# A change to a kernel

A Trainium2 kernel in Tile. Each change is traced through the code before it is run; then its result is given, and at the end why.

## The inputs

From the reference program:

~~~python
kernel_name = 'mk_xattn_ffn_d2_seqx_r8_ca89b7'
~~~

The reference program's inputs, by name, type and shape:

~~~text
x: float32 [64, 128, 128]
fside_BxSxS_0: float32 [64, 128, 128]
ctx_1024: float32 [64, 120, 128]
L0_xattn_Wq: float32 [128, 128]
L0_xattn_bq: float32 [128]
L0_xattn_Wk: float32 [128, 128]
L0_xattn_bk: float32 [128]
L0_xattn_Wv: float32 [128, 128]
L0_xattn_bv: float32 [128]
L0_xattn_Wp: float32 [128, 128]
L0_xattn_bp: float32 [128]
L0_ffn_wqkv: float32 [24, 128]
L0_ffn_w1: float32 [8, 704, 128]
L0_ffn_w2: float32 [8, 128, 352]
L1_xattn_W_q: float32 [128, 128]
L1_xattn_b_q: float32 [128]
L1_xattn_W_k: float32 [128, 128]
L1_xattn_b_k: float32 [128]
L1_xattn_W_v: float32 [128, 128]
L1_xattn_b_v: float32 [128]
L1_xattn_W_o: float32 [128, 128]
L1_xattn_b_o: float32 [128]
L1_ffn_Wg: float32 [8, 128]
L1_ffn_bg: float32 [8]
L1_ffn_W1: float32 [8, 64, 128]
L1_ffn_W2: float32 [8, 128, 64]
~~~

## The kernel

This version passes the check below.

~~~python
from contextlib import ExitStack
import concourse.bass as bass
import concourse.tile as tile
from concourse import mybir
from concourse.masks import make_identity
from concourse._compat import with_exitstack
F32 = mybir.dt.float32
AF = mybir.ActivationFunctionType
ALU = mybir.AluOpType
AX = mybir.AxisListType
PSUM = bass.MemoryType.PSUM
ET = mybir.EngineType
ORDERED = {ET.PE, ET.Activation, ET.DVE}
B = 64
GB = 4
NG = B // GB
S = 128
D = 128
H = 16
HD = 8
NV = 2
NS = 4
KF = 128
KC = 120
E = 8
F = 352
FCH = ((0, 128), (128, 128), (256, 96))
R = 64
EPS = 1e-5
SCALE = HD ** -0.5
BIG = 3.0e38
@with_exitstack
def transformer_kernel(ctx, tc, a, out):
    nc = tc.nc
    const = ctx.enter_context(tc.tile_pool(name="const", bufs=1))
    resid = ctx.enter_context(tc.tile_pool(name="resid", bufs=1))
    xg = []
    for g in range(NG):
        t = resid.tile([S, GB, D], F32, name=f"x_{g}", tag=f"x_{g}")
        xg.append(t)
    def load_x(g):
        nc.sync.dma_start(
            xg[g], a["x"][g * GB : (g + 1) * GB].rearrange("b p d -> p b d")
        )
    for g in range(4):
        load_x(g)
    ident = const.tile([128, 128], F32, name="ident")
    make_identity(nc, ident)
    eps = const.tile([128, 1], F32, name="eps")
    nc.vector.memset(eps, EPS)
    def load_const(name, shape, src):
        t = const.tile(shape, F32, name=f"c_{name}", tag=f"c_{name}")
        nc.sync.dma_start(t, src)
        return t
    def load_row(name, n):
        return load_const(name, [128, n], a[name].partition_broadcast(128))
    def attention_weights(p):
        return dict(
            wq=load_const(p + "wq", [D, NV, 128], a[p + "wq"]),
            wk=load_const(p + "wk", [D, NV, 128], a[p + "wk"]),
            wv=load_const(p + "wv", [D, D], a[p + "wv"]),
            wo=load_const(p + "wo", [D, D], a[p + "wo"]),
            bq=load_const(p + "bq", [128, NS], a[p + "bq"]),
            bk=load_const(p + "bk", [128, NV], a[p + "bk"]),
            bv=load_row(p + "bv", D),
            bo=load_row(p + "bo", D),
        )
    hmask = load_const("hmask", [128, 2], a["hmask"])
    l0 = attention_weights("a0_")
    stat = ctx.enter_context(tc.tile_pool(name="stat", bufs=4))
    rows = ctx.enter_context(tc.tile_pool(name="rows", bufs=2))
    class Norm:
        def __init__(self, n):
            self.mv = const.tile([S, B, 2], F32, name=f"mv_{n}", tag=f"mv_{n}")
            self.rstd = const.tile([S, B], F32, name=f"rstd_{n}", tag=f"rstd_{n}")
            self.n = n
        def stats(self, b):
            st = stat.tile([S, 6], F32, name="st", tag="st")
            nc.vector.bn_stats(st, xg[b // GB][:, b % GB, :])
            nc.vector.bn_aggr(self.mv[:, b, :], st)
        def roots(self, b0, b1):
            sd = stat.tile([S, B], F32, name="sd", tag="sd", bufs=2)
            nc.scalar.activation(
                sd[:, b0:b1], self.mv[:, b0:b1, 1], AF.Sqrt, bias=eps
            )
            nc.vector.reciprocal(self.rstd[:, b0:b1], sd[:, b0:b1])
        def transposed(self, g, pt, dst):
            for j in range(GB):
                b = g * GB + j
                xn = rows.tile([S, D], F32, name="xn", tag="xn", bufs=4)
                nc.vector.tensor_scalar(
                    xn, xg[g][:, j, :], self.mv[:, b, 0:1], self.rstd[:, b : b + 1],
                    ALU.subtract, ALU.mult,
                )
                nc.tensor.transpose(pt[:, j * S : (j + 1) * S], xn, ident)
            nc.scalar.copy(dst, pt)
    norms = [Norm(n) for n in range(4)]
    def attention(layer, w, norm, after, first):
        chunks = [(0, KF), (KF, KC)] if first else [(0, KC)]
        nc_ = len(chunks)
        nk = sum(n for _, n in chunks)
        n0 = chunks[0][1]
        with ExitStack() as es:
            keep = es.enter_context(tc.tile_pool(name=f"keep{layer}", bufs=1))
            work = es.enter_context(tc.tile_pool(name=f"work{layer}", bufs=2))
            ps_a = es.enter_context(tc.tile_pool(name=f"ps_a{layer}", bufs=3, space=PSUM))
            ps_b = es.enter_context(tc.tile_pool(name=f"ps_b{layer}", bufs=3, space=PSUM))
            ps_m = es.enter_context(tc.tile_pool(name=f"ps_m{layer}", bufs=2, space=PSUM))
            k2, vs, nm = [], [], []
            for s in range(2):
                k = keep.tile([128, NV, GB, nk], F32, name=f"k2_{s}", tag=f"k2_{s}")
                k2.append(k)
                cv = []
                for c, (_, n) in enumerate(chunks):
                    v = keep.tile([n, GB, H // 2, 2, 32], F32, name=f"v_{s}_{c}", tag=f"v_{s}_{c}")
                    if c == 0:
                        nc.gpsimd.memset(v, 0.0)
                        for i in range(2):
                            nc.gpsimd.memset(v[:, :, :, i, 16 * i + HD : 16 * i + HD + 1], 1.0)
                    cv.append(v)
                vs.append(cv)
                m = keep.tile([S, NS, 128], F32, name=f"nm_{s}", tag=f"nm_{s}")
                nc.gpsimd.memset(m, 0.0)
                nm.append(m)
            src, q4s, xnTs, ps_, pavs, pts, ots = {}, {}, {}, {}, {}, {}, {}
            def loads(g):
                s = g % 2
                n = KF if first else KC
                t = work.tile([D, GB, n], F32, name="kvT", tag="kvT")
                nc.sync.dma_start(t, a["fsideT" if first else "ctxT"][:, g * GB : (g + 1) * GB, :])
                src[g] = t
                if first:
                    for v in range(NV):
                        nc.sync.dma_start(
                            k2[s][:, v, :, KF:], a["ctx_k"][:, v, g * GB : (g + 1) * GB, :]
                        )
                    nc.sync.dma_start(
                        vs[s][1].rearrange("k b h i w -> k b (h i w)"),
                        a["ctx_v"][:, g * GB : (g + 1) * GB, :],
                    )
            def mtile():
                return ps_m.tile([128, 512], F32, name="ps_m", tag="ps_m")
            def prep_x(g):
                xnT = work.tile([D, GB * S], F32, name="xnT", tag="xnT", bufs=1)
                norm.transposed(g, mtile(), xnT)
                xnTs[g] = xnT
                q4s[g] = work.tile([128, GB, NS, S], F32, name="q4", tag="q4")
            def prep_q(g, v):
                pq = mtile()
                nc.tensor.matmul(pq, lhsT=w["wq"][:, v, :], rhs=xnTs[g], start=True, stop=True)
                for i in range(2):
                    s = 2 * v + i
                    nc.scalar.activation(
                        q4s[g][:, :, s, :], pq.rearrange("p (b q) -> p b q", b=GB),
                        AF.Identity, bias=w["bq"][:, s : s + 1], scale=hmask[:, i : i + 1],
                    )
            def prep_k(g, v):
                pk = mtile()
                nc.tensor.matmul(
                    pk[:, : GB * n0], lhsT=w["wk"][:, v, :],
                    rhs=src[g].rearrange("d b k -> d (b k)"), start=True, stop=True,
                )
                nc.scalar.activation(
                    k2[g % 2][:, v, :, 0:n0], pk[:, : GB * n0].rearrange("p (b k) -> p b k", b=GB),
                    AF.Identity, bias=w["bk"][:, v : v + 1],
                )
            def prep_v(g):
                kvT = src.pop(g)
                pv = mtile()
                for j in range(GB):
                    nc.tensor.matmul(
                        pv[:n0, j * D : (j + 1) * D], lhsT=kvT[:, j, :], rhs=w["wv"],
                        start=True, stop=True,
                    )
                pv5 = pv[:n0, :].rearrange("k (b h i d) -> k b h i d", b=GB, i=2, d=HD)
                bv5 = w["bv"][:n0, :].rearrange("k (h i d) -> k h i d", i=2, d=HD)
                for i in range(2):
                    nc.vector.tensor_tensor(
                        vs[g % 2][0][:, :, :, i, 16 * i : 16 * i + HD], pv5[:, :, :, i, :],
                        bv5[:, :, i, :].unsqueeze(1).to_broadcast([n0, GB, H // 2, HD]),
                        ALU.add,
                    )
                nc.gpsimd.tensor_tensor(
                    xg[g], xg[g], w["bo"].unsqueeze(1).to_broadcast([S, GB, D]), ALU.add
                )
            def prep(g, step):
                if step == 0:
                    prep_x(g)
                    prep_q(g, 0)
                elif step == 1:
                    prep_q(g, 1)
                    prep_k(g, 0)
                elif step == 2:
                    prep_k(g, 1)
                    prep_v(g)
            def max_bank(b, ra, v):
                g, j = divmod(b, GB)
                r = slice(32 * ra, 32 * ra + 32)
                slots = range(2 * v, 2 * v + 2) if first else range(NS)
                pa = ps_a.tile([S, len(slots), nk], F32, name="ps_a", tag="ps_a")
                def mm(u, s):
                    nc.tensor.matmul(
                        pa[:, u, :], lhsT=q4s[g][r, j, s, :], rhs=k2[g % 2][r, s // 2, j, :],
                        start=True, stop=True,
                    )
                half = len(slots) // 2
                parts = [
                    lambda p=p: [mm(u, s) for u, s in enumerate(slots) if u // half == p]
                    for p in range(2)
                ]
                def reduce():
                    nc.vector.tensor_reduce(
                        nm[b % 2][:, slots[0] : slots[-1] + 1, 32 * ra + 16], pa, AX.X, ALU.max,
                        negate=True,
                    )
                return parts, reduce
            def score_bank(b, ra, c):
                g, j = divmod(b, GB)
                k0, n = chunks[c]
                r = slice(32 * ra, 32 * ra + 32)
                pb = ps_b.tile([128, 512], F32, name="ps_b", tag="ps_b")
                def mm(v):
                    nc.tensor.matmul(
                        pb[:n, v * 256 : (v + 1) * 256],
                        lhsT=k2[g % 2][r, v, j, k0 : k0 + n],
                        rhs=q4s[g][r, j, 2 * v : 2 * v + 2, :].rearrange("p s q -> p (s q)"),
                        start=True, stop=True,
                    )
                def exp():
                    nc.scalar.activation(ps_[b][:n, c, ra, :], pb[:n], AF.Exp, scale=SCALE)
                return [lambda: mm(0), lambda: mm(1)], exp
            def round_(ba, bc, rnd):
                one, two = ((0, 2), (1, 3)) if rnd % 2 == 0 else ((1, 3), (0, 2))
                left = [max_bank(ba, ra, rnd // 2) for ra in one] if ba is not None else []
                right = [score_bank(bc, ra, rnd // 2) for ra in two] if bc is not None else []
                banks = [x for pair in zip(left, right) for x in pair] if left and right else left + right
                for u in range(2):
                    for parts, _ in banks:
                        parts[u]()
                for _, after_ in banks:
                    after_()
            def shift(b):
                g, j = divmod(b, GB)
                pm = mtile()
                for s in range(NS):
                    nc.tensor.transpose(pm[:, s * S : (s + 1) * S], nm[b % 2][:, s, :], ident)
                q = q4s[g][:, j, :, :].rearrange("p s q -> p (s q)")
                nc.vector.tensor_tensor(q, q, pm, ALU.add)
            def values(b, v):
                g, j = divmod(b, GB)
                if v == 0:
                    pavs[b] = mtile()
                pav = pavs[b]
                p = ps_[b]
                for i in range(2):
                    for c, (_, n) in enumerate(chunks):
                        for ra in range(4):
                            nc.tensor.matmul(
                                pav[32 * ra : 32 * ra + 32, v * S : (v + 1) * S],
                                lhsT=vs[g % 2][c][:, j, 4 * v + ra, i, :],
                                rhs=p[:n, c, ra, (2 * v + i) * S : (2 * v + i + 1) * S],
                                start=(i == 0 and c == 0), stop=(i == 1 and c == nc_ - 1),
                            )
            def out1(b):
                ov = rows.tile([128, NV * S], F32, name="ov", tag="ov")
                nc.scalar.copy(ov, pavs.pop(b)[:, : NV * S])
                ots[b] = ov
            def out2(b):
                ov = ots.pop(b)
                pt = mtile()
                for v in range(NV):
                    nc.tensor.transpose(pt[:, v * 128 : (v + 1) * 128], ov[:, v * S : (v + 1) * S], ident)
                pt = pt[:, : NV * 128].rearrange("q (h w) -> q h w", w=16)
                rs = stat.tile([S, H], F32, name="rs", tag="rs")
                nc.vector.reciprocal(rs, pt[:, :, HD])
                o = rows.tile([S, H, HD], F32, name="o", tag="o")
                nc.vector.tensor_tensor(
                    o, pt[:, :, 0:HD], rs.unsqueeze(2).to_broadcast([S, H, HD]), ALU.mult
                )
                pts[b] = o
            def out3(b):
                po = ps_m.tile([128, 2, D], F32, name="ps_o", tag="ps_m")
                nc.tensor.transpose(po[:, 0, :], pts[b].rearrange("q h d -> q (h d)"), ident)
                oT = rows.tile([D, S], F32, name="oT", tag="oT")
                nc.scalar.copy(oT, po[:, 0, :])
                pts[b] = po, oT
            def out4(b):
                g, j = divmod(b, GB)
                po, oT = pts.pop(b)
                nc.tensor.matmul(po[:, 1, :], lhsT=oT, rhs=w["wo"], start=True, stop=True)
                xr = xg[g][:, j, :]
                nc.vector.tensor_tensor(xr, xr, po[:, 1, :], ALU.add)
                after.stats(b)
            loads(0)
            yield
            for step in range(3):
                prep(0, step)
            nr = 4 if first else 2
            for it in range(B + 2):
                ba = it if it < B else None
                bc = it - 1 if 0 <= it - 1 < B else None
                bd = it - 2 if it >= 2 else None
                if bc is not None:
                    ps_[bc] = work.tile([128, nc_, 4, 512], F32, name="p", tag="p")
                def outs(k):
                    if bd is not None:
                        (out1, out2, out3, out4)[k](bd)
                if bd is not None:
                    values(bd, 0)
                    values(bd, 1)
                outs(0)
                if it % GB == 1 and it // GB + 1 < NG:
                    loads(it // GB + 1)
                for rnd in range(nr):
                    round_(ba, bc, rnd)
                    if nr == 4:
                        outs(rnd + 1) if rnd < 3 else None
                    else:
                        outs(rnd + 1)
                if ba is not None and it % GB and it // GB + 1 < NG:
                    prep(it // GB + 1, it % GB - 1)
                if nr == 2:
                    outs(3)
                if ba is not None:
                    shift(ba)
                ps_.pop(it - 2, None)
                yield
    def best(lg, n, pool):
        def tl(name, w=E):
            return pool.tile([S, n, w], F32, name=name, tag=name)
        def wide(x):
            return x.to_broadcast([S, n, E])
        order_b = order[:, 0:E].unsqueeze(1).to_broadcast([S, n, E])
        def first_at(l, m, name):
            eq = tl("eq")
            nc.vector.tensor_tensor(eq, l, wide(m), ALU.is_equal)
            nc.vector.tensor_tensor(eq, eq, order_b, ALU.mult)
            at = tl("at", 1)
            nc.vector.tensor_reduce(at, eq, AX.X, ALU.max)
            one = tl(name)
            nc.vector.tensor_tensor(one, order_b, wide(at), ALU.is_equal)
            return one
        m1, m2 = tl("m1", 1), tl("m2", 1)
        nc.vector.tensor_reduce(m1, lg, AX.X, ALU.max)
        one1 = first_at(lg, m1, "one1")
        cap = tl("cap")
        nc.vector.tensor_scalar(cap, one1, -BIG, BIG / 2.0, ALU.mult, ALU.add)
        rest = tl("rest")
        nc.vector.tensor_tensor(rest, lg, cap, ALU.min)
        nc.vector.tensor_reduce(m2, rest, AX.X, ALU.max)
        one2 = first_at(rest, m2, "one2")
        e2 = tl("e2", 1)
        nc.vector.tensor_tensor(e2, m2, m1, ALU.subtract)
        nc.scalar.activation(e2, e2, AF.Exp)
        s1, s2 = tl("s1", 1), tl("s2", 1)
        nc.vector.tensor_scalar(s1, e2, 1.0, None, ALU.add)
        nc.vector.reciprocal(s1, s1)
        nc.vector.tensor_tensor(s2, e2, s1, ALU.mult)
        nc.vector.tensor_tensor(one1, one1, wide(s1), ALU.mult)
        nc.vector.tensor_tensor(one2, one2, wide(s2), ALU.mult)
        return one1, one2
    order = const.tile([128, E], F32, name="order")
    for e in range(E):
        nc.vector.memset(order[:, e : e + 1], float(E - e))
    steps = attention(0, l0, norms[0], norms[1], True)
    next(steps)
    for b in range(4 * GB):
        norms[0].stats(b)
    norms[0].roots(0, 4 * GB)
    next(steps)
    for g in range(4, NG):
        load_x(g)
    l1 = attention_weights("a1_")
    w1 = load_const("w1T", [D, E, 2 * F], a["w1T"])
    w2 = const.tile([128, E, 3, D], F32, name="w2")
    for c, (f0, n) in enumerate(FCH):
        nc.sync.dma_start(
            w2[:n, :, c, :], a["w2T"][:, f0 : f0 + n, :].rearrange("e p d -> p e d")
        )
    wr0 = load_const("wqkvT", [D, 3 * E], a["wqkvT"])
    wr1 = load_const("wgT", [D, E], a["wgT"])
    bg = load_row("bg", E)
    lw1 = load_const("lw1T", [D, E * R], a["lw1T"])
    lw2 = load_const("lw2T", [128, 4, D], a["lw2T"].rearrange("(c p) d -> p c d", p=128))
    for b in range(4 * GB, B):
        norms[0].stats(b)
    norms[0].roots(4 * GB, B)
    with tc.manual_schedule(engines=ORDERED):
        for _ in steps:
            pass
    QT = 16
    gates = const.tile([S, B, E], F32, name="gates")
    def gated(x, g, po, e):
        for j in range(GB):
            b = g * GB + j
            nc.vector.scalar_tensor_tensor(
                x[:, j, :], po[:, j, :], gates[:, b, e : e + 1], x[:, j, :], ALU.mult, ALU.add
            )
    def routed(layer, norm, nlog, wr, xnTs, ps, to_logits):
        norm.roots(0, B)
        lt = []
        with tc.tile_pool(name=f"route{layer}", bufs=2) as rp:
            for q0 in range(0, B, QT):
                lg = rp.tile([S, QT, nlog], F32, name="lg", tag="lg")
                for g in range(q0 // GB, (q0 + QT) // GB):
                    norm.transposed(g, ps.tile([128, 512], F32, name="ps_x", tag="ps_x"), xnTs[g])
                    pl = ps.tile([S, GB, nlog], F32, name="ps_l", tag="ps_l")
                    for j in range(GB):
                        nc.tensor.matmul(
                            pl[:, j, :], lhsT=xnTs[g][:, j * S : (j + 1) * S], rhs=wr,
                            start=True, stop=True,
                        )
                    nc.vector.tensor_copy(lg[:, g * GB - q0 : g * GB - q0 + GB, :], pl)
                one1, one2 = best(to_logits(lg, rp), QT, rp)
                gt = gates[:, q0 : q0 + QT, :]
                nc.vector.tensor_tensor(gt, one1, one2, ALU.add)
    def logits0(mix, rp):
        n = QT
        q = mix[:, :, 0:E].unsqueeze(3).to_broadcast([S, n, E, E])
        k = mix[:, :, E : 2 * E].unsqueeze(2).to_broadcast([S, n, E, E])
        v = mix[:, :, 2 * E : 3 * E].unsqueeze(2).to_broadcast([S, n, E, E])
        p = rp.tile([S, n, E, E], F32, name="pp", tag="pp")
        r1 = rp.tile([S, n, E], F32, name="r1", tag="r1")
        r2 = rp.tile([S, n, E], F32, name="r2", tag="r2")
        nc.vector.tensor_tensor(p, q, k, ALU.mult)
        nc.vector.tensor_reduce(r1, p, AX.X, ALU.max)
        nc.vector.tensor_tensor(p, p, r1.unsqueeze(3).to_broadcast([S, n, E, E]), ALU.subtract)
        nc.scalar.activation(p, p, AF.Exp)
        nc.vector.tensor_reduce(r1, p, AX.X, ALU.add)
        nc.vector.tensor_tensor(p, p, v, ALU.mult)
        nc.vector.tensor_reduce(r2, p, AX.X, ALU.add)
        nc.vector.reciprocal(r1, r1)
        nc.vector.tensor_tensor(r2, r2, r1, ALU.mult)
        return r2
    def logits1(lg, rp):
        nc.vector.tensor_tensor(lg, lg, bg.unsqueeze(1).to_broadcast([S, QT, E]), ALU.add)
        return lg
    def transposed_tiles(pool):
        made = []
        for g in range(NG):
            t = pool.tile([D, GB * S], F32, name=f"xnT_{g}", tag=f"xnT_{g}")
            made.append(t)
        return made
    with ExitStack() as es:
        keep = es.enter_context(tc.tile_pool(name="keepf0", bufs=1))
        work = es.enter_context(tc.tile_pool(name="workf0", bufs=2))
        xnTs = transposed_tiles(keep)
        with tc.tile_pool(name="ps_r0", bufs=2, space=PSUM) as ps:
            routed(0, norms[1], 3 * E, wr0, xnTs, ps, logits0)
        ps_h = es.enter_context(tc.tile_pool(name="ps_h", bufs=3, space=PSUM))
        ps_o = es.enter_context(tc.tile_pool(name="ps_of0", bufs=2, space=PSUM))
        def hidden(g, e):
            hT = work.tile([128, 3, GB * S], F32, name="hT", tag="hT")
            for c, (f0, n) in enumerate(FCH):
                pa = ps_h.tile([128, 512], F32, name="pa", tag="pa")
                nc.tensor.matmul(pa[:n], lhsT=w1[:, e, f0 : f0 + n], rhs=xnTs[g], start=True, stop=True)
                pg = ps_h.tile([128, 512], F32, name="pg", tag="pg")
                nc.tensor.matmul(
                    pg[:n], lhsT=w1[:, e, F + f0 : F + f0 + n], rhs=xnTs[g], start=True, stop=True
                )
                sa = work.tile([128, GB * S], F32, name="sa", tag="sa", bufs=3)
                nc.scalar.activation(sa[:n], pa[:n], AF.Silu)
                nc.vector.tensor_tensor(hT[:n, c, :], sa[:n], pg[:n], ALU.mult)
            return hT
        def project(g, e, hT):
            po = ps_o.tile([S, GB, D], F32, name="po", tag="po")
            for j in range(GB):
                for c, (_, n) in enumerate(FCH):
                    nc.tensor.matmul(
                        po[:, j, :], lhsT=hT[:n, c, j * S : (j + 1) * S], rhs=w2[:n, e, c, :],
                        start=(c == 0), stop=(c == 2),
                    )
            gated(xg[g], g, po, e)
            if e == E - 1:
                for j in range(GB):
                    norms[2].stats(g * GB + j)
        pending = None
        for g in range(NG):
            for e in range(E):
                hT = hidden(g, e)
                if pending is not None:
                    project(*pending)
                pending = (g, e, hT)
        project(*pending)
    steps = attention(1, l1, norms[2], norms[3], False)
    next(steps)
    norms[2].roots(0, B)
    with tc.manual_schedule(engines=ORDERED):
        for _ in steps:
            pass
    with ExitStack() as es:
        keep = es.enter_context(tc.tile_pool(name="keepf1", bufs=1))
        work = es.enter_context(tc.tile_pool(name="workf1", bufs=2))
        xnTs = transposed_tiles(keep)
        with tc.tile_pool(name="ps_r1", bufs=2, space=PSUM) as ps:
            routed(1, norms[3], E, wr1, xnTs, ps, logits1)
        nc.vector.tensor_scalar(gates, gates, 2.0, None, ALU.mult)
        ps_h = es.enter_context(tc.tile_pool(name="ps_h1", bufs=3, space=PSUM))
        ps_o = es.enter_context(tc.tile_pool(name="ps_of1", bufs=4, space=PSUM))
        def lowrank(g):
            hT = work.tile([128, 4, GB * S], F32, name="hT", tag="hT")
            for c in range(4):
                ph = ps_h.tile([128, 512], F32, name="ph", tag="ph")
                nc.tensor.matmul(
                    ph, lhsT=lw1[:, c * 128 : (c + 1) * 128], rhs=xnTs[g], start=True, stop=True
                )
                nc.scalar.activation(hT[:, c, :], ph, AF.Gelu)
            return hT
        def finish(g, hT):
            for e in range(E):
                r = slice(R * (e % 2), R * (e % 2) + R)
                po = ps_o.tile([S, GB, D], F32, name="po", tag="po")
                for j in range(GB):
                    nc.tensor.matmul(
                        po[:, j, :], lhsT=hT[r, e // 2, j * S : (j + 1) * S], rhs=lw2[r, e // 2, :],
                        start=True, stop=True,
                    )
                gated(xg[g], g, po, e)
            nc.sync.dma_start(out[g * GB : (g + 1) * GB].rearrange("b p d -> p b d"), xg[g])
        pending = None
        for g in range(NG):
            hT = lowrank(g)
            if pending is not None:
                finish(*pending)
            pending = (g, hT)
        finish(*pending)
def _laid_out(inp):
    import numpy as np
    A = {k: np.asarray(v) for k, v in inp.items()}
    def padded_w(w):
        p = np.zeros((w.shape[0], NV, 4, 32), np.float32)
        p[..., : 2 * HD] = w.reshape(-1, NV, 4, 2 * HD)
        return p.reshape(-1, NV, 128)
    def slots_b(b):
        p = np.zeros((4, 32, NV, 2), np.float32)
        for i in range(2):
            p[:, i * HD : (i + 1) * HD, :, i] = b.reshape(NV, 4, 2, HD)[:, :, i].transpose(1, 2, 0)
        return p.reshape(128, NS)
    def keys_b(b):
        p = padded_w(b.reshape(1, D)).reshape(NV, 4, 32).copy()
        p[:, :, 2 * HD] = 1.0
        return p.reshape(NV, 128).T
    o = {"x": A["x"]}
    o["fsideT"] = A["fside_BxSxS_0"].transpose(2, 0, 1)
    c = A["ctx_1024"]
    o["ctxT"] = c.transpose(2, 0, 1)
    k = padded_w(c.reshape(B * KC, D)).reshape(B, KC, NV, 4, 32).copy()
    k[..., 2 * HD] = 1.0
    o["ctx_k"] = k.reshape(B, KC, NV, 128).transpose(3, 2, 0, 1)
    v = np.zeros((B, KC, H // 2, 2, 32), np.float32)
    for i in range(2):
        v[:, :, :, i, 16 * i : 16 * i + HD] = c.reshape(B, KC, H // 2, 2, HD)[:, :, :, i]
        v[:, :, :, i, 16 * i + HD] = 1.0
    o["ctx_v"] = v.reshape(B, KC, H * 32).transpose(1, 0, 2)
    m = np.zeros((4, 32, 2), np.float32)
    for i in range(2):
        m[:, i * HD : (i + 1) * HD, i] = 1.0
    o["hmask"] = m.reshape(128, 2)
    for p, l, names, tr in (
        ("a0_", "L0_xattn_", ("Wq", "bq", "Wk", "bk", "Wv", "bv", "Wp", "bp"), False),
        ("a1_", "L1_xattn_", ("W_q", "b_q", "W_k", "b_k", "W_v", "b_v", "W_o", "b_o"), True),
    ):
        wq, bq, wk, bk, wv, bv, wo, bo = (A[l + n] for n in names)
        if tr:
            wq, wk, wv, wo = wq.T, wk.T, wv.T, wo.T
        o[p + "wq"], o[p + "wk"] = padded_w(wq), padded_w(wk)
        o[p + "bq"], o[p + "bk"] = slots_b(bq), keys_b(bk)
        o[p + "wv"], o[p + "bv"] = wv, bv
        o[p + "wo"], o[p + "bo"] = wo, bo
    o["wqkvT"] = A["L0_ffn_wqkv"].T
    o["w1T"] = A["L0_ffn_w1"].transpose(2, 0, 1)
    o["w2T"] = A["L0_ffn_w2"].transpose(0, 2, 1)
    o["wgT"] = A["L1_ffn_Wg"].T
    o["bg"] = A["L1_ffn_bg"]
    o["lw1T"] = A["L1_ffn_W1"].transpose(2, 0, 1).reshape(D, E * R)
    o["lw2T"] = A["L1_ffn_W2"].transpose(0, 2, 1).reshape(E * R, D)
    return {k: np.ascontiguousarray(v) for k, v in o.items()}
def kernel(**inputs):
    import concourse.bacc as _bacc
    from concourse.bass_utils import run_bass_kernel_spmd as _run
    nc = _bacc.Bacc("TRN2", target_bir_lowering=False, num_devices=1)
    arrays, args = {}, {}
    for name, v in _laid_out(inputs).items():
        arrays[f"in_{name}"] = v
        args[name] = nc.dram_tensor(
            f"in_{name}", v.shape, mybir.dt.from_np(v.dtype), kind="ExternalInput"
        ).ap()
    out = nc.dram_tensor("out_x", (B, S, D), F32, kind="ExternalOutput").ap()
    with tile.TileContext(nc) as tc:
        transformer_kernel(tc, args, out)
    r = _run(nc, [arrays], core_ids=[0])
    return r.results[0]["out_x"]
~~~

## The check

Each version is built for the chip and then run in the instruction-level simulator with its race detector on. The run must end, and the outputs must be finite and agree with the reference within bounds. A version can fail by a data race, a semaphore race, a deadlock, NaN or inf, wrong values, a read of memory that it has not written, or a refusal by the build. The simulator fills memory that was never written with NaN and refuses most reads of bytes that still belong to an earlier tile. Tile gives a tile its slot at its first write; tiles of one tag take their slots in the order in which the code first writes them, while other ready work may be reordered; a deadlock over slots is found when the kernel is built.

## Change 1, to the kernel above

~~~diff
--- before.py
+++ after.py
@@ -5,6 +5,7 @@
 from concourse.masks import make_identity
 from concourse._compat import with_exitstack
 F32 = mybir.dt.float32
+I32 = mybir.dt.int32
 AF = mybir.ActivationFunctionType
 ALU = mybir.AluOpType
 AX = mybir.AxisListType
@@ -24,7 +25,10 @@
 KC = 120
 E = 8
 F = 352
-FCH = ((0, 128), (128, 128), (256, 96))
+NF = 3
+TT = 256
+CAP = B * S + TT
+NTL = (2 * B * S + E * (TT - 1)) // TT
 R = 64
 EPS = 1e-5
 SCALE = HD ** -0.5
@@ -84,16 +88,19 @@
                 sd[:, b0:b1], self.mv[:, b0:b1, 1], AF.Sqrt, bias=eps
             )
             nc.vector.reciprocal(self.rstd[:, b0:b1], sd[:, b0:b1])
-        def transposed(self, g, pt, dst):
+        def transposed(self, g, pt, dst, pool=rows, bufs=4):
+            made = []
             for j in range(GB):
                 b = g * GB + j
-                xn = rows.tile([S, D], F32, name="xn", tag="xn", bufs=4)
+                xn = pool.tile([S, D], F32, name="xn", tag="xn", bufs=bufs)
+                made.append(xn)
                 nc.vector.tensor_scalar(
                     xn, xg[g][:, j, :], self.mv[:, b, 0:1], self.rstd[:, b : b + 1],
                     ALU.subtract, ALU.mult,
                 )
                 nc.tensor.transpose(pt[:, j * S : (j + 1) * S], xn, ident)
             nc.scalar.copy(dst, pt)
+            return made
     norms = [Norm(n) for n in range(4)]
     def attention(layer, w, norm, after, first):
         chunks = [(0, KF), (KF, KC)] if first else [(0, KC)]
@@ -356,9 +363,7 @@
         nc.vector.tensor_scalar(s1, e2, 1.0, None, ALU.add)
         nc.vector.reciprocal(s1, s1)
         nc.vector.tensor_tensor(s2, e2, s1, ALU.mult)
-        nc.vector.tensor_tensor(one1, one1, wide(s1), ALU.mult)
-        nc.vector.tensor_tensor(one2, one2, wide(s2), ALU.mult)
-        return one1, one2
+        return one1, one2, s1, s2
     order = const.tile([128, E], F32, name="order")
     for e in range(E):
         nc.vector.memset(order[:, e : e + 1], float(E - e))
@@ -371,16 +376,15 @@
     for g in range(4, NG):
         load_x(g)
     l1 = attention_weights("a1_")
-    w1 = load_const("w1T", [D, E, 2 * F], a["w1T"])
-    w2 = const.tile([128, E, 3, D], F32, name="w2")
-    for c, (f0, n) in enumerate(FCH):
-        nc.sync.dma_start(
-            w2[:n, :, c, :], a["w2T"][:, f0 : f0 + n, :].rearrange("e p d -> p e d")
-        )
     wr0 = load_const("wqkvT", [D, 3 * E], a["wqkvT"])
     wr1 = load_const("wgT", [D, E], a["wgT"])
     bg = load_row("bg", E)
     lw1 = load_const("lw1T", [D, E * R], a["lw1T"])
+    upper = load_const("upper", [128, 128], a["upper"])
+    ones = load_const("ones", [128, 128], a["ones"])
+    steps256 = load_row("steps256", CAP // TT)
+    tiles = load_const("tiles", [1, NTL], a["tiles"])
+    first_row = load_row("first_row", E)
     lw2 = load_const("lw2T", [128, 4, D], a["lw2T"].rearrange("(c p) d -> p c d", p=128))
     for b in range(4 * GB, B):
         norms[0].stats(b)
@@ -389,31 +393,6 @@
         for _ in steps:
             pass
     QT = 16
-    gates = const.tile([S, B, E], F32, name="gates")
-    def gated(x, g, po, e):
-        for j in range(GB):
-            b = g * GB + j
-            nc.vector.scalar_tensor_tensor(
-                x[:, j, :], po[:, j, :], gates[:, b, e : e + 1], x[:, j, :], ALU.mult, ALU.add
-            )
-    def routed(layer, norm, nlog, wr, xnTs, ps, to_logits):
-        norm.roots(0, B)
-        lt = []
-        with tc.tile_pool(name=f"route{layer}", bufs=2) as rp:
-            for q0 in range(0, B, QT):
-                lg = rp.tile([S, QT, nlog], F32, name="lg", tag="lg")
-                for g in range(q0 // GB, (q0 + QT) // GB):
-                    norm.transposed(g, ps.tile([128, 512], F32, name="ps_x", tag="ps_x"), xnTs[g])
-                    pl = ps.tile([S, GB, nlog], F32, name="ps_l", tag="ps_l")
-                    for j in range(GB):
-                        nc.tensor.matmul(
-                            pl[:, j, :], lhsT=xnTs[g][:, j * S : (j + 1) * S], rhs=wr,
-                            start=True, stop=True,
-                        )
-                    nc.vector.tensor_copy(lg[:, g * GB - q0 : g * GB - q0 + GB, :], pl)
-                one1, one2 = best(to_logits(lg, rp), QT, rp)
-                gt = gates[:, q0 : q0 + QT, :]
-                nc.vector.tensor_tensor(gt, one1, one2, ALU.add)
     def logits0(mix, rp):
         n = QT
         q = mix[:, :, 0:E].unsqueeze(3).to_broadcast([S, n, E, E])
@@ -435,53 +414,216 @@
     def logits1(lg, rp):
         nc.vector.tensor_tensor(lg, lg, bg.unsqueeze(1).to_broadcast([S, QT, E]), ALU.add)
         return lg
-    def transposed_tiles(pool):
-        made = []
-        for g in range(NG):
-            t = pool.tile([D, GB * S], F32, name=f"xnT_{g}", tag=f"xnT_{g}")
-            made.append(t)
-        return made
+    def routed(layer, norm, nlog, wr, ps, to_logits, xnT_of, chosen, pool=rows, bufs=4):
+        norm.roots(0, B)
+        with tc.tile_pool(name=f"route{layer}", bufs=2) as rp:
+            for q0 in range(0, B, QT):
+                lg = rp.tile([S, QT, nlog], F32, name="lg", tag="lg")
+                made = []
+                for g in range(q0 // GB, (q0 + QT) // GB):
+                    xnT = xnT_of(g)
+                    made += norm.transposed(
+                        g, ps.tile([128, 512], F32, name="ps_x", tag="ps_x"), xnT, pool, bufs
+                    )
+                    pl = ps.tile([S, GB, nlog], F32, name="ps_l", tag="ps_l")
+                    for j in range(GB):
+                        nc.tensor.matmul(
+                            pl[:, j, :], lhsT=xnT[:, j * S : (j + 1) * S], rhs=wr,
+                            start=True, stop=True,
+                        )
+                    nc.vector.tensor_copy(lg[:, g * GB - q0 : g * GB - q0 + GB, :], pl)
+                chosen(q0, made, *best(to_logits(lg, rp), QT, rp), rp)
     with ExitStack() as es:
         keep = es.enter_context(tc.tile_pool(name="keepf0", bufs=1))
         work = es.enter_context(tc.tile_pool(name="workf0", bufs=2))
-        xnTs = transposed_tiles(keep)
+        hbm = es.enter_context(tc.tile_pool(name="hbm", bufs=1, space=bass.MemoryType.DRAM))
+        xs = hbm.tile([E * CAP, D], F32, name="xs", tag="xs")
+        ys = hbm.tile([NTL * TT, D], F32, name="ys", tag="ys")
+        at = keep.tile([S, B, 2], I32, name="at", tag="at")
+        posns = keep.tile([S, 2, B], F32, name="posns", tag="posns")
+        chosen = keep.tile([S, 2, B, E], F32, name="chosen", tag="chosen")
+        share = keep.tile([S, B, 2], F32, name="share", tag="share")
+        zero = keep.tile([S, TT], F32, name="zero", tag="zero")
+        nc.vector.memset(zero, 0.0)
+        filled = [first_row]
+        def dispatch(q0, made, one1, one2, s1, s2, rp):
+            m = rp.tile([S, QT, E], F32, name="m", tag="m")
+            nc.vector.tensor_tensor(m, one1, one2, ALU.add)
+            before = ps.tile([S, QT, E], F32, name="before", tag="before", bufs=1)
+            total = ps.tile([S, QT, E], F32, name="total", tag="total", bufs=1)
+            flat = m.rearrange("p q e -> p (q e)")
+            nc.tensor.matmul(before.rearrange("p q e -> p (q e)"), lhsT=upper, rhs=flat, start=True, stop=True)
+            nc.tensor.matmul(total.rearrange("p q e -> p (q e)"), lhsT=ones, rhs=flat, start=True, stop=True)
+            n = rp.tile([S, E, QT], F32, name="n", tag="n")
+            nc.vector.tensor_copy(n, total.rearrange("p q e -> p e q"))
+            sums = rp.tile([S, 1 + E * QT], F32, name="sums", tag="sums")
+            nc.vector.memset(sums[:, 0:1], 0.0)
+            nc.vector.tensor_tensor_scan(
+                sums[:, 1:], n.rearrange("p e q -> p (e q)"), zero[:, : E * QT], 0.0, ALU.add, ALU.add
+            )
+            low = sums[:, : E * QT].rearrange("p (e q) -> p e q", e=E)
+            high = sums[:, 1:].rearrange("p (e q) -> p e q", e=E)
+            start = rp.tile([S, E], F32, name="start", tag="start")
+            nc.vector.tensor_tensor(start, filled[-1], low[:, :, 0], ALU.subtract)
+            after = keep.tile([S, E], F32, name=f"filled_{q0}", tag=f"filled_{q0}")
+            nc.vector.tensor_tensor(after, start, high[:, :, QT - 1], ALU.add)
+            filled.append(after)
+            row = rp.tile([S, E, QT], F32, name="row", tag="row")
+            nc.vector.tensor_tensor(row, low, before.rearrange("p q e -> p e q"), ALU.add)
+            nc.vector.tensor_tensor(row, row, start.unsqueeze(2).to_broadcast([S, E, QT]), ALU.add)
+            for k, one in enumerate((one1, one2)):
+                nc.vector.tensor_copy(chosen[:, k, q0 : q0 + QT, :], one)
+                nc.vector.tensor_tensor(one, one, row.rearrange("p e q -> p q e"), ALU.mult)
+                pos = posns[:, k, q0 : q0 + QT]
+                nc.vector.tensor_reduce(pos, one, AX.X, ALU.add)
+                nc.vector.tensor_copy(at[:, q0 : q0 + QT, k], pos)
+            nc.vector.tensor_copy(share[:, q0 : q0 + QT, 0:1], s1)
+            nc.vector.tensor_copy(share[:, q0 : q0 + QT, 1:2], s2)
+            for j in range(QT):
+                for k in range(2):
+                    nc.gpsimd.indirect_dma_start(
+                        xs, bass.IndirectOffsetOnAxis(at[:, q0 + j, k : k + 1], 0), made[j], None
+                    )
+        def xnT_of(g):
+            return work.tile([D, GB * S], F32, name="xnT", tag="xnT")
         with tc.tile_pool(name="ps_r0", bufs=2, space=PSUM) as ps:
-            routed(0, norms[1], 3 * E, wr0, xnTs, ps, logits0)
-        ps_h = es.enter_context(tc.tile_pool(name="ps_h", bufs=3, space=PSUM))
+            nc.sync.dma_start(
+                xs[E * CAP - TT :].rearrange("(h p) d -> p h d", p=S),
+                zero.rearrange("p (h d) -> p h d", h=2),
+            )
+            routed(0, norms[1], 3 * E, wr0, ps, logits0, xnT_of, dispatch, keep, 2 * QT)
+        def small(name, shape, dt=F32):
+            return keep.tile(shape, dt, name=name, tag=name)
+        top = filled[-1]
+        count = small("count", [S, E])
+        nc.vector.tensor_tensor(count, top, first_row, ALU.subtract)
+        used = small("used", [S, E, CAP // TT])
+        shape = [S, E, CAP // TT]
+        nc.vector.tensor_tensor(
+            used, count.unsqueeze(2).to_broadcast(shape), steps256.unsqueeze(1).to_broadcast(shape),
+            ALU.is_gt,
+        )
+        nt = small("nt", [S, E])
+        nc.vector.tensor_reduce(nt, used, AX.X, ALU.add)
+        begin_w = small("begin", [S, 1 + E])
+        nc.vector.memset(begin_w[:, 0:1], 0.0)
+        nc.vector.tensor_tensor_scan(begin_w[:, 1:], nt, zero[:, :E], 0.0, ALU.add, ALU.add)
+        begin = begin_w[0:1, :]
+        shape = [1, NTL, E]
+        ge = small("ge", shape)
+        begin_b = begin[:, :E].unsqueeze(1).to_broadcast(shape)
+        nc.vector.tensor_tensor(ge, tiles.unsqueeze(2).to_broadcast(shape), begin_b, ALU.is_ge)
+        te, tb, tr = small("te", [1, NTL]), small("tb", [1, NTL]), small("tr", [1, NTL])
+        nc.vector.tensor_reduce(te, ge, AX.X, ALU.add)
+        nc.vector.tensor_scalar(te, te, 1.0, None, ALU.subtract)
+        nc.vector.tensor_tensor(ge, ge, begin_b, ALU.mult)
+        nc.vector.tensor_reduce(tb, ge, AX.X, ALU.max)
+        nc.vector.tensor_tensor(tr, tiles, tb, ALU.subtract)
+        nc.vector.tensor_scalar(tr, tr, float(TT), None, ALU.mult)
+        none = small("none", [1, NTL])
+        nc.vector.tensor_tensor(none, tiles, begin[:, E:].to_broadcast([1, NTL]), ALU.is_ge)
+        nc.vector.tensor_scalar(none, none, float(B * S), None, ALU.mult)
+        nc.vector.tensor_tensor(tr, tr, none, ALU.add)
+        nc.vector.tensor_scalar(tr, tr, float(B * S), None, ALU.min)
+        nc.vector.tensor_scalar(tb, te, float(CAP), None, ALU.mult)
+        nc.vector.tensor_tensor(tr, tr, tb, ALU.add)
+        te_i, tr_i, top_i = small("te_i", [1, NTL], I32), small("tr_i", [1, NTL], I32), small("top_i", [1, E], I32)
+        nc.vector.tensor_copy(te_i, te)
+        nc.vector.tensor_copy(tr_i, tr)
+        nc.vector.tensor_copy(top_i, top[0:1, :])
+        def value(ap, most):
+            return nc.values_load(
+                ap, engines=(ET.SP,), min_val=0, max_val=most,
+                skip_runtime_bounds_check_because="it is clamped where it is made",
+            )
+        move = small("move", [S, E])
+        nc.vector.tensor_scalar(move, begin_w[:, :E], float(TT), None, ALU.mult)
+        nc.vector.tensor_tensor(move, move, first_row, ALU.subtract)
+        back = keep.tile([S, B, 2], I32, name="back", tag="back")
+        for k in range(2):
+            nc.vector.tensor_tensor(
+                chosen[:, k], chosen[:, k], move.unsqueeze(1).to_broadcast([S, B, E]), ALU.mult
+            )
+            by = small(f"by_{k}", [S, B])
+            nc.vector.tensor_reduce(by, chosen[:, k], AX.X, ALU.add)
+            nc.vector.tensor_tensor(back[:, :, k], by, posns[:, k], ALU.add)
+        for e in range(E):
+            r = value(top_i[:, e : e + 1], E * CAP - TT)
+            nc.sync.dma_start(
+                xs[bass.ds(r, TT)].rearrange("(h p) d -> p h d", p=S),
+                zero.rearrange("p (h d) -> p h d", h=2),
+            )
+        ps_x = es.enter_context(tc.tile_pool(name="ps_x0", bufs=2, space=PSUM))
+        ps_h = es.enter_context(tc.tile_pool(name="ps_h", bufs=4, space=PSUM))
         ps_o = es.enter_context(tc.tile_pool(name="ps_of0", bufs=2, space=PSUM))
-        def hidden(g, e):
-            hT = work.tile([128, 3, GB * S], F32, name="hT", tag="hT")
-            for c, (f0, n) in enumerate(FCH):
-                pa = ps_h.tile([128, 512], F32, name="pa", tag="pa")
-                nc.tensor.matmul(pa[:n], lhsT=w1[:, e, f0 : f0 + n], rhs=xnTs[g], start=True, stop=True)
-                pg = ps_h.tile([128, 512], F32, name="pg", tag="pg")
-                nc.tensor.matmul(
-                    pg[:n], lhsT=w1[:, e, F + f0 : F + f0 + n], rhs=xnTs[g], start=True, stop=True
-                )
-                sa = work.tile([128, GB * S], F32, name="sa", tag="sa", bufs=3)
-                nc.scalar.activation(sa[:n], pa[:n], AF.Silu)
-                nc.vector.tensor_tensor(hT[:n, c, :], sa[:n], pg[:n], ALU.mult)
-            return hT
-        def project(g, e, hT):
-            po = ps_o.tile([S, GB, D], F32, name="po", tag="po")
-            for j in range(GB):
-                for c, (_, n) in enumerate(FCH):
+        w_of, x_of, xT_of, hT_of = {}, {}, {}, {}
+        def fetch(t):
+            e = value(te_i[:, t : t + 1], E - 1)
+            r = value(tr_i[:, t : t + 1], E * CAP - TT)
+            w = work.tile([128, NF, 3 * 128], F32, name="we", tag="we", bufs=4)
+            nc.sync.dma_start(
+                w.rearrange("p c f -> p (c f)"), a["w12"][bass.ds(e, 1)].rearrange("e p f -> p (e f)")
+            )
+            x = work.tile([S, 2, D], F32, name="xe", tag="xe", bufs=4)
+            nc.sync.dma_start(x, xs[bass.ds(r, TT)].rearrange("(h p) d -> p h d", p=S))
+            w_of[t], x_of[t] = w, x
+        def turn(t):
+            x = x_of.pop(t)
+            pt = ps_x.tile([D, TT], F32, name="pt", tag="pt")
+            for h in range(2):
+                nc.tensor.transpose(pt[:, h * S : (h + 1) * S], x[:, h, :], ident)
+            xT = work.tile([D, TT], F32, name="xT", tag="xT")
+            nc.scalar.copy(xT, pt)
+            xT_of[t] = xT
+        def hidden(t):
+            w, xT = w_of[t], xT_of.pop(t)
+            hT = work.tile([128, NF, TT], F32, name="hT", tag="hT")
+            for c in range(NF):
+                ph = ps_h.tile([128, 2, TT], F32, name="ph", tag="ph")
+                for u in range(2):
                     nc.tensor.matmul(
-                        po[:, j, :], lhsT=hT[:n, c, j * S : (j + 1) * S], rhs=w2[:n, e, c, :],
-                        start=(c == 0), stop=(c == 2),
-                    )
-            gated(xg[g], g, po, e)
-            if e == E - 1:
-                for j in range(GB):
-                    norms[2].stats(g * GB + j)
-        pending = None
-        for g in range(NG):
-            for e in range(E):
-                hT = hidden(g, e)
-                if pending is not None:
-                    project(*pending)
-                pending = (g, e, hT)
-        project(*pending)
+                        ph[:, u, :], lhsT=w[:, c, u * 128 : (u + 1) * 128], rhs=xT, start=True, stop=True
+                    )
+                sa = work.tile([128, TT], F32, name="sa", tag="sa", bufs=3)
+                nc.scalar.activation(sa, ph[:, 0, :], AF.Silu)
+                nc.vector.tensor_tensor(hT[:, c, :], sa, ph[:, 1, :], ALU.mult)
+            hT_of[t] = hT
+        def project(t):
+            w, hT = w_of.pop(t), hT_of.pop(t)
+            po = ps_o.tile([S, 2, D], F32, name="po", tag="po")
+            for h in range(2):
+                for c in range(NF):
+                    nc.tensor.matmul(
+                        po[:, h, :], lhsT=hT[:, c, h * S : (h + 1) * S], rhs=w[:, c, 256:],
+                        start=(c == 0), stop=(c == NF - 1),
+                    )
+            y = work.tile([S, 2, D], F32, name="y", tag="y", bufs=3)
+            nc.vector.tensor_copy(y, po)
+            nc.sync.dma_start(ys[t * TT : (t + 1) * TT].rearrange("(h p) d -> p h d", p=S), y)
+        for t in range(3):
+            fetch(t)
+        turn(0)
+        for t in range(NTL):
+            if t + 1 < NTL:
+                turn(t + 1)
+            hidden(t)
+            if t:
+                project(t - 1)
+            if t + 3 < NTL:
+                fetch(t + 3)
+        project(NTL - 1)
+        for b in range(B):
+            y = work.tile([S, 2, D], F32, name="yb", tag="yb", bufs=8)
+            xr = xg[b // GB][:, b % GB, :]
+            for k in range(2):
+                nc.gpsimd.indirect_dma_start(
+                    y[:, k, :], None, ys, bass.IndirectOffsetOnAxis(back[:, b, k : k + 1], 0)
+                )
+            for k in range(2):
+                nc.vector.scalar_tensor_tensor(
+                    xr, y[:, k, :], share[:, b, k : k + 1], xr, ALU.mult, ALU.add
+                )
+            norms[2].stats(b)
     steps = attention(1, l1, norms[2], norms[3], False)
     next(steps)
     norms[2].roots(0, B)
@@ -491,9 +633,24 @@
     with ExitStack() as es:
         keep = es.enter_context(tc.tile_pool(name="keepf1", bufs=1))
         work = es.enter_context(tc.tile_pool(name="workf1", bufs=2))
-        xnTs = transposed_tiles(keep)
+        gates = keep.tile([S, B, E], F32, name="gates", tag="gates")
+        xnTs = []
+        for g in range(NG):
+            t = keep.tile([D, GB * S], F32, name=f"xnT_{g}", tag=f"xnT_{g}")
+            xnTs.append(t)
+        def gated(x, g, po, e):
+            for j in range(GB):
+                b = g * GB + j
+                nc.vector.scalar_tensor_tensor(
+                    x[:, j, :], po[:, j, :], gates[:, b, e : e + 1], x[:, j, :], ALU.mult, ALU.add
+                )
+        def weigh(q0, made, one1, one2, s1, s2, rp):
+            gt = gates[:, q0 : q0 + QT, :]
+            for one, s in ((one1, s1), (one2, s2)):
+                nc.vector.tensor_tensor(one, one, s.to_broadcast([S, QT, E]), ALU.mult)
+            nc.vector.tensor_tensor(gt, one1, one2, ALU.add)
         with tc.tile_pool(name="ps_r1", bufs=2, space=PSUM) as ps:
-            routed(1, norms[3], E, wr1, xnTs, ps, logits1)
+            routed(1, norms[3], E, wr1, ps, logits1, lambda g: xnTs[g], weigh)
         nc.vector.tensor_scalar(gates, gates, 2.0, None, ALU.mult)
         ps_h = es.enter_context(tc.tile_pool(name="ps_h1", bufs=3, space=PSUM))
         ps_o = es.enter_context(tc.tile_pool(name="ps_of1", bufs=4, space=PSUM))
@@ -568,8 +725,20 @@
         o[p + "wv"], o[p + "bv"] = wv, bv
         o[p + "wo"], o[p + "bo"] = wo, bo
     o["wqkvT"] = A["L0_ffn_wqkv"].T
-    o["w1T"] = A["L0_ffn_w1"].transpose(2, 0, 1)
-    o["w2T"] = A["L0_ffn_w2"].transpose(0, 2, 1)
+    w1 = np.zeros((E, D, 2, NF * 128), np.float32)
+    w1[..., :F] = A["L0_ffn_w1"].reshape(E, 2, F, D).transpose(0, 3, 1, 2)
+    w2 = np.zeros((E, NF * 128, D), np.float32)
+    w2[:, :F] = A["L0_ffn_w2"].transpose(0, 2, 1)
+    w12 = np.concatenate(
+        [w1.reshape(E, D, 2, NF, 128).transpose(0, 1, 3, 2, 4).reshape(E, D, NF, 256),
+         w2.reshape(E, NF, 128, D).transpose(0, 2, 1, 3)], axis=3,
+    )
+    o["w12"] = w12.reshape(E, D, NF * 384)
+    o["upper"] = np.triu(np.ones((128, 128), np.float32), 1)
+    o["ones"] = np.ones((128, 128), np.float32)
+    o["steps256"] = np.arange(CAP // TT, dtype=np.float32) * TT
+    o["tiles"] = np.arange(NTL, dtype=np.float32).reshape(1, -1)
+    o["first_row"] = np.arange(E, dtype=np.float32) * CAP
     o["wgT"] = A["L1_ffn_Wg"].T
     o["bg"] = A["L1_ffn_bg"]
     o["lw1T"] = A["L1_ffn_W1"].transpose(2, 0, 1).reshape(D, E * R)
~~~

### Trace

1. The diff in order.
- Constants: `I32`, `NF=3`, `TT=256`, `CAP=8448`, `NTL`; `FCH` goes.
- `transposed`: the caller chooses the pool and bufs of tag `xn`, and a list of tiles is returned.
- `best`: returns masks plus `s1`, `s2`, unscaled.
- Loads: `w1`, `w2` leave; `upper`, `ones`, `steps256`, `tiles`, `first_row` come.
- `routed`: takes `xnT_of` and a callback; `gates` and `gated` move to layer 1.
- Layer 0 FFN: scatter into DRAM tile `xs`, 71 dynamic tiles, results in `ys`, gather back. A new PSUM pool and new SBUF tags.
- Host: `w12` and five index arrays.

2. Sizes. `CAP = 64*128+256 = 8448`, and `CAP // TT = 33`. `NTL = (16384+8*255)//256 = 18424//256 = 71`. Every token takes two experts, so counts sum to 16384; the sum of ceil(n_e/256) is at most floor((16384+2040)/256) = 71. No routing needs a 72nd tile.

3. Are two rows ever sent to one place? `before` uses `lhsT=upper`, `triu(...,1)`, and a matmul gives lhsT.T @ rhs, so partition m receives the sum over k<m. `total` is the column sum on every partition. `n` is laid out (e q), and the scan into `sums[:, 1:]` with `sums[:, 0:1]` at 0 makes `low` exclusive and `high` inclusive. `start = filled[-1] - low[:, :, 0]` removes earlier experts; `row = low + before + start` is the running row in expert e. First trip: `filled[-1]` is `first_row`, e*8448. Then `after = start + high[:, :, QT-1]` is the old fill plus this quarter's count. The trips q0 = 16, 32 and 48 continue from there. `cap` gives the first choice -BIG/2, so the second is a different expert. Positions are unique, at most 67583 and exact in fp32; the int32 copy is exact. The skill's warning about repeated scatter indices does not apply.

4. In `dispatch`, is the mask spoiled before it is saved? `tensor_copy(chosen[:, k, ...], one)` precedes `one *= row` on the same tile, and Tile orders the pair. `m` is formed from both masks earlier. `s1`, `s2` go to `share`, shapes [S,16,1]. Inside `routed` the name `chosen` is the callback parameter, whereas `dispatch` sees the outer tile; `ps` is bound by the `with` before the call. No clash.

5. Are all rows that `fetch` reads written? Expert e with n rows owns `first_row[e]..top-1` by scatter. Each of eight DMAs writes zeros at `xs[ds(top, 256)]`. The last tile reaches at most 255 rows past top, inside that block. For n=0 there is no tile. For n=8192 the zero block is 8192..8447, still in the region. Unused tiles: all eight `begin` values are <= t, so te=7; `none` is 8192, and the min holds tr at 8192, hence row 7*8448+8192 = 67328 = `E*CAP - TT`. That tail is zeroed first, by the DMA before `routed`. Reads end at 67584, the tensor's end.

6. Tile choice by hand: with nt = 8, 0, 9, ..., begin = 0, 8, 8, 17. At t=0 only experts with begin 0 count: te=0, tr=0. At t=8, begin 0, 8, 8 count, so te=2, skipping the empty expert, and tb=8, tr=0. At t=16, tr=8*256. Trailing empty experts have begin equal to the total, thus are not chosen while t is below it. `used` counts thresholds i*256 below n, which is the ceiling.

7. Return addressing: `move = begin*256 - first_row`; its masked sum plus `posns` gives begin*256 plus the index inside the expert. That lies under 71*256, and every `ys` row is written by some `project(t)`, t=0..70. The prologue/loop order projects t-1 and then 70 after the loop. Gather, share-weighted add and `norms[2].stats(b)` follow; all 64 b are covered.

8. Ordering through DRAM. Scatter goes on the Pool queue, zero writes and fetches on SP. The Trainium skill's DMA page says DMAs are ordered only by a completion semaphore. `xs` and `ys` are pool tiles, so Tile's access history provides the RAW and WAW edges; here, addresses held in a register or an index tile do not narrow the tile named. The scatter reads `made[j]` from a tile of `xn`, so slot reuse waits for the DMA.

9. Slots. `xn` has 32 in `keep`; a quarter holds 16 until its scatters, so two quarters fit. `xnT` has 2, each consumed by four matmuls before the next but one. `we` has 4: at t, tiles t-1..t+2 exist, and `project(t-1)` precedes `fetch(t+3)` in the code, so tile t+3 takes t-1's slot. `xe` 4, live at most three. `hT` 2: `hidden(t)` while t-1 waits, and t-2 was projected. `xT` 2, `turn(t+1)` before `hidden(t)`: exactly two live. `yb` 8. No cycle.

10. PSUM. Route: `ps_x` 2, `ps_l` 2, `before` 1, `total` 1, six banks. FFN: 2+4+2 = 8, all of it; `ph` is 2*256*4 = 2 KiB, one bank, and `po` and `pt` 1 KiB each. The groups in `ph` (u=0, 1) and `po` (h=0 through c=2, then h=1) run one after the other in separate columns, so a later start clears bits only after the earlier group has finished.

11. SBUF. `w1` 22528, `w2` 12288, `gates` 2048 leave const. In layer 0, 32 KiB of `xnT_g` are replaced by about 30 KiB in `keep`, while `work` rises from about 18 to about 49 KiB. Net below the earlier total; no sum is needed.

12. Operands. `before`, `total`, `po` reach DVE with one PSUM input each; in the new code GpSimd only issues DMAs. `w12` carries per chunk 128 a-columns, 128 gate columns, 128 w2 columns, exactly as `hidden` and `project` slice; padding above F=352 is zero, so Silu(0)*0 adds nothing.

13. Registers: 8+142 `values_load` calls on SP. Could too many be alive? Each result serves one DMA next to its load; bacc allocates registers. The printed lines do not show its limit, nor how far loads may be moved, so this stays a residual doubt. The same holds for `"e p f -> p (e f)"` on a size-1 dynamic dim.

14. Layer 1: `weigh` scales both masks and sums into `gates`, the work `best` gave up; `gated` closes over the new tile. Values are as earlier.

15. Forecast. No certain fault emerges. The riskiest access is the `fetch` read past an expert's last row; the zero write at `xs[bass.ds(r, TT)]` and the tail fill close it. What remains is builder behaviour over registers and dynamic slices. A pass is expected.

Verdict before the run: it passes the check (chance of passing: 77 in 100).

### Result

The version passed the check. It also gave the right result on a Trainium2 chip.

## Why change 1 passed

A near version produced NaN or inf:

~~~text
NonfiniteError: xs_8918 has 4480 nan elements, 13.671875%
~~~

From that version to this one (the hunks that bear on the fault; 10 others are left out):

~~~diff
--- before.py
+++ after.py
@@ -516,5 +520,10 @@
         nc.vector.tensor_reduce(tb, ge, AX.X, ALU.max)
         nc.vector.tensor_tensor(tr, tiles, tb, ALU.subtract)
-        nc.vector.tensor_scalar(tr, tr, float(TT), float(B * S), ALU.mult, ALU.min)
+        nc.vector.tensor_scalar(tr, tr, float(TT), None, ALU.mult)
+        none = small("none", [1, NTL])
+        nc.vector.tensor_tensor(none, tiles, begin[:, E:].to_broadcast([1, NTL]), ALU.is_ge)
+        nc.vector.tensor_scalar(none, none, float(B * S), None, ALU.mult)
+        nc.vector.tensor_tensor(tr, tr, none, ALU.add)
+        nc.vector.tensor_scalar(tr, tr, float(B * S), None, ALU.min)
         nc.vector.tensor_scalar(tb, te, float(CAP), None, ALU.mult)
         nc.vector.tensor_tensor(tr, tr, tb, ALU.add)
~~~

The easiest place to break is a tile with no rows. Real tiles number at most 71 but are usually fewer, and `fetch(t)` reads 256 rows of `xs` for every t below `NTL`. For a tile past the total, `te` is 7. `none` adds `float(B * S)` to `tr`, and the min brings it to 8192, so the read starts at row 67328, which the DMA before `routed` zeroed.

The near version had only `float(TT), float(B * S), ALU.mult, ALU.min`. A spare tile then read expert 7's region at (t - begin) * 256. The zero write at `xs[bass.ds(r, TT)]` covers 256 rows from expert 7's top. That completes its last real tile, but the first spare tile runs beyond it by the padding count.

The message fits. 4480 elements at 13.671875% is out of 32768, which is 256 rows of 128, so 35 rows are NaN. That is the first spare tile if expert 7's count leaves 221 modulo 256 (count not printed, so likely). The rule comes from the check: memory never written holds NaN. The ten other hunks are not printed; they are left out as not bearing on the fault.

The trace in hindsight. The forecast was right. Step 5 decided it: "`none` is 8192, and the min holds tr at 8192, hence row 7*8448+8192 = 67328", with "That tail is zeroed first". The `none` lines are what the near version lacked; it already had the min.

Step 11 is false in "`work` rises from about 18 to about 49 KiB": the tags sum to 49152 bytes, which is 48 KiB. Its conclusion stands. Step 14 is inexact in "the work `best` gave up": `best` gave up only the two scalings, and the sum into `gates` stood in the old `routed`.

Step 8 guessed that register or index addresses "do not narrow the tile named"; no printed line shows it. Step 13 left bacc's register limit and the size-1 rearrange open. The pass, with a right result on a chip, settles that the 150 loads and the dynamic slices build and run, and that no race was reported.

To carry over. When a kernel runs a fixed worst-case number of data-dependent tiles, trace the address that the spare tiles read, and check that those rows, not only the padding of the last real tile, are written first.
